# A change to a kernel

A Trainium2 kernel in raw Bass. Each change is traced through the code before it is run; then its result is given, and at the end why.

## The inputs

From the reference program:

~~~python
kernel_name = 'mk_adj_preln_d4_adj_64_9318b7'
~~~

The reference program's inputs, by name, type and shape:

~~~text
x: float32 [4096, 64]
adj: float32 [4096, 4096]
L0_gnn_t: float32 [1]
L1_gnn_W: float32 [2, 128, 64]
L2_gnn_weight: float32 [64, 64]
L2_gnn_bias: float32 [64]
L3_gnn_t: float32 [1]
L3_gnn_B: float32 [64, 64]
L3_gnn_W1: float32 [65, 256]
L3_gnn_b1: float32 [256]
L3_gnn_W2: float32 [256, 64]
L3_gnn_b2: float32 [64]
~~~

## The kernel

This version passes the check below. Parts that the changes do not touch are left out, as marked.

~~~python
from contextlib import ExitStack
import numpy as np
import concourse.bass as bass
from concourse import mybir
ALU = mybir.AluOpType
ACT = mybir.ActivationFunctionType
AX_X = mybir.AxisListType.X
F32 = mybir.dt.float32
F16 = mybir.dt.float16
BF16 = mybir.dt.bfloat16
U16 = mybir.dt.uint16
P = 128
N = 4096
D = 64
NT = N // P
W = 512
NC = N // W
TQ = 4
NQ = NT // TQ
BLK = TQ * W
EPS = 1e-5
PRO_GROUPS = 4
L0, L1A, L1B, L2, L3 = range(5)
SPLIT_SWEEPS = (L0, L1A, L1B, L3)
CACHED = (0, 4)
RINGED = (1, 2, 3, 5, 6, 7)
NR = len(RINGED)
SCALE = 4096.0
UNSCALE = 1.0 / (SCALE * SCALE)
NEIGH = 100
BIT = 128.0
L2_UNSCALE = 2.0 ** (127 - NEIGH) / SCALE
XW = 2 * D + 2
COLS = {}
# ... lines 35 to 39 left out
    _at += _n
NCOLS = _at
LN_STEPS = 5
EPI_LINKS = {L0: 4 + LN_STEPS + 2, L1A: 1, L1B: LN_STEPS + 1, L2: 1 + LN_STEPS + 1, L3: 3}
def loaded(p):
    if p == L0:
        return list(range(NQ))
    return list(reversed(RINGED)) if p == L2 else list(RINGED)
# ... lines 48 to 53 left out
    before = {L1A: 0, L1B: 1, L3: 2}[p]
    return NQ * NC + NR * NC * before + NR * c + RINGED.index(q)
def ring_no(p, c, q):
    return NR * (NC * SPLIT_SWEEPS.index(p) + c) + RINGED.index(q)
def nat_no(p, c, i=0):
    return {L0: c, L1A: 8 + c, L1B: 16 + 2 * c + i, L2: 32 + 3 * c + i, L3: 56 + c}[p]
def tr_no(p, c, i=0):
    return {L1A: c, L1B: 8 + 2 * c + i, L2: 24 + 3 * c + i}[p]
def row_no(p, c):
    return {L0: c, L1B: 8 + c, L2: 16 + c, L3: 24 + c}[p]
def ready_no(p, c):
    return {L0: 0, L2: NC, L3: 2 * NC}[p] + c
def norm_no(p, c):
    return PRO_GROUPS + {L0: 0, L1B: NC, L2: 2 * NC}[p] + c
def link_base(p, c):
    return PROLOGUE_LINKS + sum(NC * EPI_LINKS[k] for k in range(p)) + EPI_LINKS[p] * c
PROLOGUE_LINKS = PRO_GROUPS * (LN_STEPS + 2)
def sweep_steps(eng, step, finish):
    for p in range(5):
        step(p, 0, 0, (p - 1, NC - 1, 1) if p else None)
        start = 1
        if p == L0:
            step(p, 1, 1, (p, 0, 0))
            step(p, 2, 0, (p, 1, 1))
            start = 3
        with eng.Fori(start, NC - 1, 2) as c:
            step(p, c, 1, (p, c - 1, 0))
            step(p, c + 1, 0, (p, c, 1))
        step(p, NC - 1, 1, (p, NC - 2, 0))
    finish((L3, NC - 1, 1))
def gnn_kernel(nc, x_in, adj_in, wts_in, tri_in, out):
    x1_d = nc.dram_tensor("x1_rows", (P, NT * D), F32, kind="Internal").ap()
    x2_d = nc.dram_tensor("x2_rows", (P, NT * D), F32, kind="Internal").ap()
    x3_d = nc.dram_tensor("x3_rows", (P, NT * D), F32, kind="Internal").ap()
    rows_from = {L0: x_in, L1B: x1_d, L2: x2_d, L3: x3_d}
    rows_to = {L0: x1_d, L1B: x2_d, L2: x3_d, L3: out}
    with ExitStack() as ctx:
        def sb(name, shape, dt):
            return ctx.enter_context(nc.sbuf_tensor(name, shape, dt))
        def psum(name, shape, dt):
            return ctx.enter_context(nc.psum_tensor(name, shape, dt))
        def sem(name):
            return ctx.enter_context(nc.semaphore(name))
        cache = sb("cache", [P, NC * 2 * 2 * BLK], F16)
        ring = sb("ring", [P, 2, 2 * BLK], F16)
        land = sb("land", [P, 4, BLK], F32)
        X = [sb(f"X{i}", [P, NT * XW], F16) for i in range(2)]
# ... lines 101 to 107 left out
        natS = sb("natS", [P, 4 * (D + 1)], F32)
        xin = sb("xin", [P, 4 * D], F32)
        zS = sb("zS", [P, 4 * D], F32)
        tS = sb("tS", [P, 4 * D], F32)
        hS = sb("hS", [P, 4 * D], F32)
        rowsum = sb("rowsum", [P, NT], F32)
        st = sb("st", [P, 16], F32)
        var = sb("var", [P, 8], F32)
        rstd = sb("rstd", [P, 8], F32)
        power = sb("power", [P, 8], F32)
        hbias = sb("hbias", [P, 2], F32)
        uS = ring[:, 0, :].bitcast(BF16)
        wS = ring[:, 1, :]
        hidS = land[:, 0, :]
        x_all = cache[:, 15 * 2 * BLK:16 * 2 * BLK].bitcast(F32)
        pro = cache[:, 14 * 2 * BLK:15 * 2 * BLK].bitcast(F32)
        tri_f = cache[:, 13 * 2 * BLK:14 * 2 * BLK].bitcast(F32)
        accA = psum("accA", [P, 2, W], F32)
# ... lines 126 to 134 left out
        nat_done, nat_evac, nat_used = sem("nat_done"), sem("nat_evac"), sem("nat_used")
        tr_done, tr_evac = sem("tr_done"), sem("tr_evac")
        h_ready = sem("h_ready")
        x_ready = sem("x_ready")
        link = sem("link")
        const_ready = sem("const_ready")
        rows_in, rows_out = sem("rows_in"), sem("rows_out")
        rows_used, rows_ready = sem("rows_used"), sem("rows_ready")
        var_ready, rstd_ready = sem("var_ready"), sem("rstd_ready")
        power_ready = sem("power_ready")
# ... lines 145 to 147 left out
        w_used = sem("w_used")
        def wt(name, rows=P, lo=0, hi=None):
            a, b = COLS[name]
            return wts[0:rows, a + lo:(b if hi is None else a + hi)]
        def chunk_tiles(x, c, lo, n):
            v = x[:, bass.ds(c * (4 * XW), 4 * XW)].rearrange("p (t w) -> p t w", w=XW)
            return v[:, :, lo:lo + n]
        def tile(x, t, lo, n):
            return x[:, t * XW + lo:t * XW + lo + n]
        def cached(c, q, part, k=0, n=TQ):
            return cache[:, bass.ds(c * (4 * BLK) + ((q // 4) * 2 + part) * BLK + k * W, n * W)]
        def ringed(r, part, k=0, n=TQ):
            return ring[:, r % 2, part * BLK + k * W:part * BLK + (k + n) * W]
        def rows4(t):
            return t[:, 0:4 * D].rearrange("p (t d) -> p t d", d=D)
        def spread(col):
            return col.rearrange("p (t o) -> p t o", o=1).to_broadcast([P, col.shape[1], D])
        def over_tiles(name):
            return wt(name).rearrange("p (o d) -> p o d", o=1).to_broadcast([P, 4, D])
# ... lines 167 to 172 left out
            def step(p, c, par, before):
                qs = loaded(p)
                for i, q in enumerate(qs):
                    if p == L0:
                        if i >= 4:
                            sp.wait_ge(split_ready, split_no(p, c, q - 4) + 1)
                        elif not (isinstance(c, int) and c == 0):
                            sp.wait_ge(split_ready, split_no(p, c - 1, q + 4) + 1)
                    else:
                        if i >= 3:
                            pp, pc, pq = p, c, qs[i - 3]
                        elif isinstance(c, int) and c == 0:
                            pp, pc = p - 1, NC - 1
                            pq = [b for b in loaded(pp) if b % 4 == q % 4][-1]
                        else:
                            pp, pc, pq = p, c - 1, qs[i + 3]
                        if pp == L2:
                            sp.wait_ge(u_ready, NT * pc + NT - TQ * pq)
                        else:
                            sp.wait_ge(split_ready, split_no(pp, pc, pq) + 1)
                    sp.dma_start(land[:, q % 4, :], adj_in[bass.ds(c * (NQ * P) + q * P, P), :])\
                        .then_inc(landed[q % 4], 16)
            sweep_steps(sp, step, lambda before: None)
        @block.gpsimd
        def _(pool):
            def inverse_root(number, ntile):
                pool.wait_ge(var_ready, number + 1)
                nc.gpsimd.tensor_tensor(rstd[:, 0:ntile], var[:, 0:ntile], power[:, 0:ntile], ALU.pow)\
                    .then_inc(rstd_ready, 1)
            nc.gpsimd.memset(power[:, :], -0.5).then_inc(power_ready, 1)
            pool.wait_ge(power_ready, 1)
            for g in range(PRO_GROUPS):
                inverse_root(g, 8)
            with pool.Fori(0, 3 * NC) as c:
                inverse_root(PRO_GROUPS + c, 4)
        @block.scalar
        def _(act):
            def xin_read(p, c):
                if p == L0:
                    act.wait_ge(rows_used, c + 1)
                else:
                    act.wait_ge(nat_used, nat_no(p, c, 0) + 1)
            def epilogue(at, e):
                p, c, par = e
                if at == 0 and p in rows_from:
                    if not (isinstance(c, int) and c == 0):
                        xin_read(p, c - 1)
                    elif p != L0:
                        xin_read({L1B: L0, L2: L1B, L3: L2}[p], NC - 1)
                    act.dma_start(xin[:, :], rows_from[p][:, bass.ds(c * (4 * D), 4 * D)]).then_inc(rows_in, 16)
                if at == 1:
                    if p == L2:
                        act.wait_ge(w_used, 16 * (c + 1))
                    else:
                        act.wait_ge(ring_done, ring_no(p, c, NQ - 1) + 1)
                    if not (isinstance(c, int) and c == 0 and p == L0):
                        act.wait_ge(nat_done, nat_no(p, c, 0))
                    nc.scalar.activation(accS[:, :], accA[:, par, :], ACT.Copy,
                                         scale=L2_UNSCALE if p == L2 else UNSCALE).then_inc(acc_evac, 1)
                    if p == L0:
                        nc.scalar.activation(accBS[0:D + 2, :], spare[0:D + 2, par, :], ACT.Copy, scale=UNSCALE)\
                            .then_inc(accb_evac, 1)
                    if p in (L1A, L1B):
                        act.wait_ge(tr_done, tr_no(p, c, 0) + 1)
                        nc.scalar.activation(accBS[:, :], tr[:, 0:W // 2].bitcast(F16), ACT.Copy, scale=1.0 / SCALE)\
                            .then_inc(tr_evac, 1)
                if at == 3:
                    n = nat_no(p, c, 0)
                    act.wait_ge(nat_done, n + 1)
                    if not (isinstance(n, int) and n == 0):
                        act.wait_ge(nat_used, n)
                    width = 4 * (D + 1) if p == L0 else 4 * D
                    nc.scalar.activation(natS[:, 0:width], nat[:, 0:width],
                                         ACT.Tanh if p in (L1A, L1B) else ACT.Copy).then_inc(nat_evac, 1)
                if at == 5 and p in (L1B, L2):
                    i = 1 if p == L1B else 0
                    act.wait_ge(tr_done, tr_no(p, c, i) + 1)
                    nc.scalar.activation(accBS[0:D, :], tr[0:D, :], ACT.Copy).then_inc(tr_evac, 1)
                if at == 6 and p in (L1B, L2):
                    n = nat_no(p, c, 1)
                    act.wait_ge(nat_done, n + 1)
                    act.wait_ge(nat_used, n)
                    nc.scalar.activation(natS[:, 0:4 * D], nat[:, 0:4 * D], ACT.Copy, scale=SCALE)\
                        .then_inc(nat_evac, 1)
                if p == L2 and at in (6, 7):
                    h = at - 6
                    act.wait_ge(tr_done, tr_no(p, c, 1 + h) + 1)
                    nc.scalar.activation(hidS[:, h * W:(h + 1) * W], tr[:, :], ACT.Tanh, bias=hbias[:, h:h + 1])\
                        .then_inc(tr_evac, 1)
                if p == L2 and at == 7:
                    n = nat_no(p, c, 2)
                    act.wait_ge(nat_done, n + 1)
                    act.wait_ge(nat_used, n)
                    nc.scalar.activation(natS[:, 0:4 * D], nat[:, 0:4 * D], ACT.Copy).then_inc(nat_evac, 1)
                if at == 7 and p in rows_to:
                    if p == L1B:
                        act.wait_ge(nat_used, nat_no(p, c, 0) + 1)
                    else:
                        act.wait_ge(rows_ready, ready_no(p, c) + 1)
                    act.dma_start(rows_to[p][:, bass.ds(c * (4 * D), 4 * D)], zS[:, :]).then_inc(rows_out, 16)
            def main(p, c, par, b):
                if p == L2:
                    for pair in (2 * b, 2 * b + 1):
                        act.wait_ge(tri_done, 16 * c + pair + 1)
                        if pair >= 4 or not (isinstance(c, int) and c == 0):
                            act.wait_ge(w_used, 16 * c + pair - 3)
                        k = pair % 2
                        nc.scalar.activation(wS[:, (pair % 4) * 2 * W:(pair % 4 + 1) * 2 * W].bitcast(U16),
                                             spare[:, 2 * k:2 * k + 2, :].rearrange("p a b -> p (a b)"), ACT.Relu)\
                            .then_inc(w_ready, 1)
                    return
                q = b
                if q not in loaded(p):
                    return
                s = NC * p + c
                act.wait_ge(landed[q % 4], (slot_use(p, s, q) + 1) * 16)
                if p == L0 and q in CACHED:
                    hi = cached(c, q, 0)
                else:
                    n = ring_no(p, c, q)
                    if not (isinstance(n, int) and n < 2):
                        act.wait_ge(ring_done, n - 1)
                    if p == L3 and isinstance(c, int) and c == 0 and q == RINGED[1]:
                        act.wait_ge(w_used, 16 * NC)
                    hi = ringed(RINGED.index(q), 0)
                nc.scalar.activation(hi, land[:, q % 4, :], ACT.Copy, scale=SCALE).then_inc(hi_ready, 1)
            def step(p, c, par, before):
                early = p == L2 and isinstance(c, int) and c == 0
                if early:
                    for b in range(NQ):
                        epilogue(b, before)
                for b in range(NQ):
                    main(p, c, par, b)
                    if before and not early:
                        epilogue(b, before)
            def finish(before):
                for b in range(NQ):
                    epilogue(b, before)
                act.wait_ge(rows_out, 16 * 4 * NC)
            act.wait_ge(const_ready, 1)
            sweep_steps(act, step, finish)
        @block.vector
        def _(dve):
            class Links:
                def __init__(self, base):
                    self.base, self.n = base, 0
                def wait(self):
                    dve.wait_ge(link, self.base + self.n)
                def __call__(self, ins):
                    ins.then_inc(link, 1)
                    self.n += 1
                    self.wait()
            def layernorm(L, z, t, s0, ntile, number):
                s1, s2 = st[:, 0:ntile], st[:, 8:8 + ntile]
                zv = z.rearrange("p (t d) -> p t d", d=D)
                tv = t.rearrange("p (t d) -> p t d", d=D)
                qv = s0.rearrange("p (t d) -> p t d", d=D)
                L(nc.vector.tensor_reduce(s1, zv, AX_X, ALU.add))
                L(nc.vector.scalar_tensor_tensor(out=tv, in0=spread(s1), scalar=-1.0 / D, in1=zv,
                                                 op0=ALU.mult, op1=ALU.add))
                L(nc.vector.tensor_tensor(qv, tv, tv, ALU.mult))
                L(nc.vector.tensor_reduce(s2, qv, AX_X, ALU.add))
                nc.vector.tensor_scalar(var[:, 0:ntile], s2, D * EPS, None, ALU.add).then_inc(var_ready, 1)
                dve.wait_ge(rstd_ready, number + 1)
                L(nc.vector.tensor_tensor(tv, tv, spread(rstd[:, 0:ntile]), ALU.mult))
            def epilogue(at, e):
                p, c, par = e
                nv = rows4(natS)
                nxt = X[(p + 1) % 2]
                hi, lo = (chunk_tiles(nxt, c, 2, D), chunk_tiles(nxt, c, 2 + D, D)) if p != L3 else (None, None)
                here = X[p % 2]
                mine = (chunk_tiles(here, c, 2, D), chunk_tiles(here, c, 2 + D, D))
                if at == 4:
                    L = Links(link_base(p, c))
                    k = None if p == L1A else row_no(p, c)
                    n = nat_no(p, c, 0)
                    dve.wait_ge(nat_evac, n + 1)
                    if p != L1A:
                        dve.wait_ge(rows_in, (k + 1) * 16)
                        if not (isinstance(k, int) and k == 0):
                            dve.wait_ge(rows_out, k * 16)
                    if p == L0:
                        n5 = natS[:, 0:4 * (D + 1)].rearrange("p (t d) -> p t d", d=D + 1)
                        agg = n5[:, :, 0:D]
                        L(nc.vector.tensor_tensor(rows4(hS), mine[0], mine[1], ALU.add))
                        L(nc.vector.tensor_tensor(rows4(tS), rows4(hS), agg, ALU.mult))
                        L(nc.vector.tensor_reduce(st[:, 0:4], rows4(tS), AX_X, ALU.add))
                        nc.vector.tensor_copy(rowsum[:, bass.ds(c * 4, 4)].rearrange("p (t o) -> p t o", o=1),
                                              n5[:, :, D:D + 1]).then_inc(nat_used, 1)
                        L(nc.vector.tensor_scalar(st[:, 8:12], st[:, 0:4], -0.01 / SCALE, 1.0, ALU.mult, ALU.add))
                        nc.vector.scalar_tensor_tensor(out=tS[:, :], in0=hS[:, :], scalar=-0.1 / SCALE,
                                                       in1=xin[:, :], op0=ALU.mult, op1=ALU.add).then_inc(rows_used, 1)
                        dve.wait_ge(rows_used, k + 1)
                        nc.vector.tensor_tensor(rows4(zS), rows4(tS), spread(st[:, 8:12]), ALU.add)\
                            .then_inc(rows_ready, 1)
                        dve.wait_ge(rows_ready, ready_no(p, c) + 1)
                        layernorm(L, zS[:, :], tS[:, :], hS[:, :], 4, norm_no(p, c))
                        L(nc.vector.tensor_scalar(hS[:, :], tS[:, :], 0.0, 8.0 * SCALE, ALU.max, ALU.mult))
                        L(nc.vector.tensor_copy(hi, rows4(hS)))
                        nc.vector.tensor_tensor(lo, rows4(hS), hi, ALU.subtract).then_inc(x_ready, 1)
                    elif p == L1A:
                        nc.vector.tensor_scalar(hS[:, :], natS[:, 0:4 * D], SCALE, None, ALU.mult).then_inc(nat_used, 1)
                        dve.wait_ge(nat_used, n + 1)
                        L(nc.vector.tensor_copy(hi, rows4(hS)))
                        nc.vector.tensor_tensor(lo, rows4(hS), hi, ALU.subtract).then_inc(x_ready, 1)
                    elif p == L1B:
                        nc.vector.tensor_tensor(zS[:, :], xin[:, :], natS[:, 0:4 * D], ALU.add).then_inc(nat_used, 1)
                        dve.wait_ge(nat_used, n + 1)
                        layernorm(L, zS[:, :], tS[:, :], hS[:, :], 4, norm_no(p, c))
                        nc.vector.tensor_scalar(hS[:, :], tS[:, :], 0.0, 8.0, ALU.max, ALU.mult).then_inc(h_ready, 1)
                    elif p == L2:
                        nc.vector.tensor_tensor(tS[:, :], xin[:, :], natS[:, 0:4 * D], ALU.add).then_inc(nat_used, 1)
                        dve.wait_ge(nat_used, n + 1)
                        L(nc.vector.tensor_tensor(rows4(zS), rows4(tS), over_tiles("bias"), ALU.add))
                        layernorm(L, zS[:, :], tS[:, :], hS[:, :], 4, norm_no(p, c))
                        nc.vector.tensor_scalar(hS[:, :], tS[:, :], 0.0, 8.0, ALU.max, ALU.mult).then_inc(h_ready, 1)
                    else:
                        L(nc.vector.tensor_tensor(rows4(hS), mine[0], mine[1], ALU.add))
                        L(nc.vector.tensor_scalar(st[:, 0:4], rowsum[:, bass.ds(c * 4, 4)], -1.0 / SCALE, None, ALU.mult))
                        L(nc.vector.tensor_tensor(rows4(tS), rows4(hS), spread(st[:, 0:4]), ALU.mult))
                        nc.vector.tensor_tensor(hS[:, :], xin[:, :], natS[:, 0:4 * D], ALU.add).then_inc(nat_used, 1)
                        dve.wait_ge(nat_used, n + 1)
                        nc.vector.tensor_tensor(zS[:, :], hS[:, :], tS[:, :], ALU.add).then_inc(rows_ready, 1)
                if at == 7 and p in (L1B, L2):
                    L = Links(link_base(p, c) + EPI_LINKS[p] - 1)
                    dve.wait_ge(nat_evac, nat_no(p, c, 1) + 1)
                    L(nc.vector.tensor_copy(hi, rows4(natS)))
                    nc.vector.tensor_tensor(lo, rows4(natS), hi, ALU.subtract).then_inc(nat_used, 1)
                if at == 7 and p == L2:
                    dve.wait_ge(nat_evac, nat_no(p, c, 2) + 1)
                    nc.vector.tensor_tensor(tS[:, :], zS[:, :], natS[:, 0:4 * D], ALU.add).then_inc(nat_used, 1)
                    dve.wait_ge(nat_used, nat_no(p, c, 2) + 1)
                    nc.vector.tensor_tensor(rows4(zS), rows4(tS), over_tiles("b2"), ALU.add).then_inc(rows_ready, 1)
            def main(p, c, par, b):
                if p == L2:
                    q = NQ - 1 - b
                    if q not in CACHED:
                        dve.wait_ge(landed[q % 4], (slot_use(p, NC * p + c, q) + 1) * 16)
                    for i in range(TQ):
                        k = TQ - 1 - i
                        t = TQ * b + i
                        src = cached(c, q, 0, k, 1) if q in CACHED else land[:, q % 4, k * W:(k + 1) * W]
                        u = uS[:, (t % 8) * W:(t % 8 + 1) * W]
                        if t >= 8 or not (isinstance(c, int) and c == 0):
                            dve.wait_ge(tri_done, 16 * c + (t - 7) // 2 + 1)
                        if t == 0:
                            nc.vector.tensor_scalar(u, src, 0.0, None, ALU.not_equal).then_inc(u_ready, 1)
                        else:
                            dve.wait_ge(u_ready, NT * c + t)
                            prev = uS[:, ((t - 1) % 8) * W:((t - 1) % 8 + 1) * W]
                            nc.vector.scalar_tensor_tensor(out=u, in0=src, scalar=0.0, in1=prev,
                                                           op0=ALU.not_equal, op1=ALU.add).then_inc(u_ready, 1)
                    return
                q = b
                if q not in loaded(p):
                    return
                n = split_no(p, c, q)
                dve.wait_ge(hi_ready, n + 1)
                if p == L0 and q in CACHED:
                    hi, lo = cached(c, q, 0), cached(c, q, 1)
                else:
                    hi, lo = ringed(RINGED.index(q), 0), ringed(RINGED.index(q), 1)
                nc.vector.scalar_tensor_tensor(out=lo, in0=land[:, q % 4, :], scalar=SCALE, in1=hi,
                                               op0=ALU.mult, op1=ALU.subtract).then_inc(split_ready, 1)
            def step(p, c, par, before):
                early = p == L2 and isinstance(c, int) and c == 0
                first = p == L0 and isinstance(c, int) and c == 0
                if early:
                    for b in range(NQ):
                        epilogue(b, before)
                for b in range(NQ):
                    if first and b % 2 == 0:
                        prologue_group(b // 2)
                    main(p, c, par, b)
                    if before and not early:
                        epilogue(b, before)
            def finish(before):
                for b in range(NQ):
                    epilogue(b, before)
            def prologue_group(g):
                L = Links(g * (LN_STEPS + 2))
                n = 8 * D
                z, t, s0 = x_all[:, g * n:(g + 1) * n], pro[:, 0:n], pro[:, n:2 * n]
                layernorm(L, z, t, s0, 8, g)
                L(nc.vector.tensor_scalar(s0, t, 0.0, 8.0 * SCALE, ALU.max, ALU.mult))
                v = X[0][:, g * 8 * XW:(g + 1) * 8 * XW].rearrange("p (t w) -> p t w", w=XW)
                sv = s0.rearrange("p (t d) -> p t d", d=D)
                L(nc.vector.tensor_copy(v[:, :, 2:2 + D], sv))
                nc.vector.tensor_tensor(v[:, :, 2 + D:2 + 2 * D], sv, v[:, :, 2:2 + D], ALU.subtract)\
                    .then_inc(x_ready, 1)
            dve.wait_ge(wts_in_s, 16)
            dve.wait_ge(tri_in_s, 16)
            dve.wait_ge(x_in_s, 16)
            nc.vector.tensor_copy(ident16[:, :], wt("ident"))
            nc.vector.tensor_copy(triA[:, :], tri_f[:, 0:P])
# ... lines 468 to 472 left out
            nc.vector.scalar_tensor_tensor(out=hbias[:, :], in0=wt("w1t"), scalar=wt("t"), in1=wt("b1"),
                                           op0=ALU.mult, op1=ALU.add).then_inc(const_ready, 1)
            sweep_steps(dve, step, finish)
        @block.tensor
        def _(pe):
            def nat_free(n):
                if not (isinstance(n, int) and n == 0):
                    pe.wait_ge(nat_evac, n)
            def tr_free(n):
                if not (isinstance(n, int) and n == 0):
                    pe.wait_ge(tr_evac, n)
            def acc_ordinal(p, c):
                return NC * p + c
            def epilogue(at, e):
# ... lines 487 to 495 left out
                if at == 1:
# ... lines 497 to 506 left out
                    elif p in (L1A, L1B):
                        pe.wait_ge(tr_evac, tr_no(p, c, 0) + 1)
                        k = 0 if p == L1A else 1
                        for j in range(4):
# ... lines 511 to 516 left out
                            last = nc.tensor.matmul(nat[:, j * D:(j + 1) * D], accS[:, j * P:(j + 1) * P],
                                                    wt("joinA", P, 0, D), start=True, stop=True)
                    last.then_inc(nat_done, 1)
                if at == 4 and p in (L1B, L2):
                    n = tr_no(p, c, 1 if p == L1B else 0)
                    tr_free(n)
                    pe.wait_ge(h_ready, 8 * (p - L1B) + c + 1)
                    for j in range(4):
                        last = nc.tensor.matmul(tr[0:D, j * P:(j + 1) * P], hS[:, j * D:(j + 1) * D], wt("ident"),
                                                start=True, stop=True)
                    last.then_inc(tr_done, 1)
                if at == 5 and p in (L1B, L2):
                    n = nat_no(p, c, 1)
                    nat_free(n)
                    pe.wait_ge(tr_evac, tr_no(p, c, 1 if p == L1B else 0) + 1)
                    w = wt("l2w" if p == L1B else "bT", D)
                    for j in range(4):
                        last = nc.tensor.matmul(nat[:, j * D:(j + 1) * D], accBS[0:D, j * P:(j + 1) * P], w,
                                                start=True, stop=True)
                    last.then_inc(nat_done, 1)
                if at in (5, 6) and p == L2:
                    h = at - 5
                    n = tr_no(p, c, 1 + h)
                    tr_free(n)
                    nc.tensor.matmul(tr[:, :], wt("w1", D, h * P, (h + 1) * P), accBS[0:D, :], start=True, stop=True)\
                        .then_inc(tr_done, 1)
                if at == 7 and p == L2:
                    n = nat_no(p, c, 2)
                    nat_free(n)
                    pe.wait_ge(tr_evac, tr_no(p, c, 2) + 1)
                    for j in range(4):
                        for h in range(2):
                            last = nc.tensor.matmul(nat[:, j * D:(j + 1) * D],
                                                    hidS[:, h * W + j * P:h * W + (j + 1) * P],
                                                    wt("w2", P, h * D, (h + 1) * D), start=(h == 0), stop=(h == 1))
                    last.then_inc(nat_done, 1)
            def main(p, c, par, b):
                x = X[p % 2]
                if p == L2:
                    for pair in (2 * b, 2 * b + 1):
                        triangle(c, pair)
                        if pair >= 2:
                            weigh(c, par, pair - 2)
                    return
                q = b
                inring = q in RINGED
                if q in loaded(p):
                    pe.wait_ge(split_ready, split_no(p, c, q) + 1)
                if isinstance(c, int) and c == 0:
                    if p == L3:
                        pe.wait_ge(nat_used, nat_no(L2, q, 1) + 1)
                    else:
                        pe.wait_ge(x_ready, q // 2 + 1 if p == L0 else PRO_GROUPS + NC * (p - 1) + q + 1)
                for k in range(TQ):
                    t = TQ * q + k
# ... lines 572 to 600 left out
            def weigh(c, par, pair):
                pe.wait_ge(w_ready, 16 * c + pair + 1)
                for i in range(2):
                    t = 2 * pair + i
                    w = wS[:, ((pair % 4) * 2 + i) * W:((pair % 4) * 2 + i + 1) * W].bitcast(BF16)
                    last = nc.tensor.matmul(accA[:, par, :], tile(X[L2 % 2], NT - 1 - t, 2, 2 * D), w,
                                            start=(t == 0), stop=(t == NT - 1))
                last.then_inc(w_used, 1)
            def step(p, c, par, before):
                early = p == L2 and isinstance(c, int) and c == 0
                if early:
                    for b in range(NQ):
                        epilogue(b, before)
                    pe.wait_ge(nat_used, nat_no(L1B, NC - 1, 1) + 1)
                s = NC * p + c
                if not (isinstance(c, int) and c < 2 and p == L0):
                    pe.wait_ge(acc_evac, s - 1)
                    if p == L0:
                        pe.wait_ge(accb_evac, s - 1)
                for b in range(NQ):
                    main(p, c, par, b)
                    if before and not early:
                        epilogue(b, before)
                if p == L2:
                    weigh(c, par, 14)
                    weigh(c, par, 15)
            def finish(before):
                for b in range(NQ):
                    epilogue(b, before)
            pe.wait_ge(const_ready, 1)
            sweep_steps(pe, step, finish)
def kernel(x, adj, L0_gnn_t, L1_gnn_W, L2_gnn_weight, L2_gnn_bias, L3_gnn_t, L3_gnn_B, L3_gnn_W1,
# ... lines 633 to 635 left out
    def host(a):
        return np.asarray(a)
# ... lines 638 to 641 left out
    def put(name, a):
        lo, hi = COLS[name]
        wts[0:a.shape[0], lo:hi] = a
# ... lines 645 to 672 left out
    args = [nc.dram_tensor(n, a.shape, mybir.dt.from_np(a.dtype), kind="ExternalInput").ap()
            for n, a in arrays.items()]
    out = nc.dram_tensor("out_rows", (P, NT * D), F32, kind="ExternalOutput").ap()
# ... lines 676 to 680 left out
~~~

## The check

Each version is built for the chip and then run in the instruction-level simulator with its race detector on. The run must end, and the outputs must be finite and agree with the reference within bounds. A version can fail by a data race, a semaphore race, a deadlock, NaN or inf, wrong values, a read of memory that it has not written, or a refusal by the build. The simulator fills memory that was never written with NaN and refuses most reads of bytes that still belong to an earlier tile. The race detector takes semaphore waits and drains, with what follows from them, as order. Queue order serves between TensorE's matmuls and transposes, except in the row-tile case below; on another engine it does not order a compute instruction's write after an earlier compute instruction's read, whatever the distance. It also counts as data races, when nothing orders them, two engines on one PSUM bank and 32-partition quadrant, reads included; two matmuls from different row tiles of one tiling mode into one bank and quadrant; and two Pool instructions in which different Q7 cores both read or both write the same 16 partitions, the cores being counted from each operand's start partition. A wait on an engine's compute instruction covers its earlier compute instructions. Most reads of SBUF or PSUM bytes last written under another tensor's name are refused, padding included.

## Change 1, to the kernel above

~~~diff
--- before.py
+++ after.py
@@ -40,7 +40,7 @@
     _at += _n
 NCOLS = _at
 LN_STEPS = 5
-EPI_LINKS = {L0: 4 + LN_STEPS + 2, L1A: 1, L1B: LN_STEPS + 1, L2: 1 + LN_STEPS + 1, L3: 3}
+EPI_LINKS = {L0: 4 + LN_STEPS, L1A: 0, L1B: LN_STEPS, L2: 1 + LN_STEPS, L3: LN_STEPS + 5}
 def loaded(p):
     if p == L0:
         return list(range(NQ))
@@ -56,18 +56,24 @@
 def ring_no(p, c, q):
     return NR * (NC * SPLIT_SWEEPS.index(p) + c) + RINGED.index(q)
 def nat_no(p, c, i=0):
-    return {L0: c, L1A: 8 + c, L1B: 16 + 2 * c + i, L2: 32 + 3 * c + i, L3: 56 + c}[p]
+    return {L0: c, L1A: 8 + c, L1B: 16 + 2 * c + i, L2: 32 + 2 * c + i, L3: 48 + 2 * c + i}[p]
 def tr_no(p, c, i=0):
-    return {L1A: c, L1B: 8 + 2 * c + i, L2: 24 + 3 * c + i}[p]
+    return {L1A: c, L1B: 8 + 2 * c + i, L2: 24 + c, L3: 32 + 3 * c + i}[p]
 def row_no(p, c):
     return {L0: c, L1B: 8 + c, L2: 16 + c, L3: 24 + c}[p]
 def ready_no(p, c):
-    return {L0: 0, L2: NC, L3: 2 * NC}[p] + c
+    return {L0: 0, L2: NC}[p] + c
+def h_no(p, c):
+    return {L0: 0, L1B: NC, L2: 2 * NC, L3: 3 * NC}[p] + c
+def x_no(p, c):
+    return NC * p + c
 def norm_no(p, c):
-    return PRO_GROUPS + {L0: 0, L1B: NC, L2: 2 * NC}[p] + c
+    return PRO_GROUPS + {L0: 0, L1B: NC, L2: 2 * NC, L3: 3 * NC}[p] + c
 def link_base(p, c):
     return PROLOGUE_LINKS + sum(NC * EPI_LINKS[k] for k in range(p)) + EPI_LINKS[p] * c
 PROLOGUE_LINKS = PRO_GROUPS * (LN_STEPS + 2)
+HT_ACT = {L0: None, L1A: None, L1B: 6, L2: 6, L3: 5}
+HT_PE = {L0: None, L1A: None, L1B: 5, L2: 5, L3: 4}
 def sweep_steps(eng, step, finish):
     for p in range(5):
         step(p, 0, 0, (p - 1, NC - 1, 1) if p else None)
@@ -115,10 +121,12 @@
         var = sb("var", [P, 8], F32)
         rstd = sb("rstd", [P, 8], F32)
         power = sb("power", [P, 8], F32)
+        scale = sb("scale", [P, 1], F32)
         hbias = sb("hbias", [P, 2], F32)
         uS = ring[:, 0, :].bitcast(BF16)
         wS = ring[:, 1, :]
         hidS = land[:, 0, :]
+        yS = land[:, 0, 2 * W:2 * W + 4 * D]
         x_all = cache[:, 15 * 2 * BLK:16 * 2 * BLK].bitcast(F32)
         pro = cache[:, 14 * 2 * BLK:15 * 2 * BLK].bitcast(F32)
         tri_f = cache[:, 13 * 2 * BLK:14 * 2 * BLK].bitcast(F32)
@@ -136,6 +144,7 @@
         tr_done, tr_evac = sem("tr_done"), sem("tr_evac")
         h_ready = sem("h_ready")
         x_ready = sem("x_ready")
+        hi_rows = sem("hi_rows")
         link = sem("link")
         const_ready = sem("const_ready")
         rows_in, rows_out = sem("rows_in"), sem("rows_out")
@@ -199,12 +208,41 @@
                 pool.wait_ge(var_ready, number + 1)
                 nc.gpsimd.tensor_tensor(rstd[:, 0:ntile], var[:, 0:ntile], power[:, 0:ntile], ALU.pow)\
                     .then_inc(rstd_ready, 1)
+            def split_rows(p, c):
+                nxt = X[(p + 1) % 2]
+                hi, lo = chunk_tiles(nxt, c, 2, D), chunk_tiles(nxt, c, 2 + D, D)
+                if p == L0:
+                    pool.wait_ge(h_ready, h_no(p, c) + 1)
+                    v = rows4(hS)
+                elif p == L1A:
+                    pool.wait_ge(x_ready, PRO_GROUPS + x_no(p, c))
+                    pool.wait_ge(nat_evac, nat_no(p, c, 0) + 1)
+                    nc.gpsimd.tensor_tensor(yS[:, :], natS[:, 0:4 * D], scale[:, 0:1].to_broadcast([P, 4 * D]), ALU.mult)\
+                        .then_inc(nat_used, 1)
+                    pool.wait_ge(nat_used, nat_no(p, c, 0) + 1)
+                    v = rows4(yS)
+                else:
+                    pool.wait_ge(nat_evac, nat_no(p, c, 1) + 1)
+                    v = rows4(natS)
+                nc.gpsimd.tensor_copy(hi, v).then_inc(hi_rows, 1)
+                pool.wait_ge(hi_rows, x_no(p, c) + 1)
+                nc.gpsimd.tensor_tensor(lo, v, hi, ALU.subtract)\
+                    .then_inc(x_ready if p in (L0, L1A) else nat_used, 1)
+            def epilogue(e):
+                p, c, par = e
+                if p != L1A:
+                    inverse_root(norm_no(p, c), 4)
+                if p != L3:
+                    split_rows(p, c)
+            def step(p, c, par, before):
+                if before:
+                    epilogue(before)
             nc.gpsimd.memset(power[:, :], -0.5).then_inc(power_ready, 1)
-            pool.wait_ge(power_ready, 1)
+            nc.gpsimd.memset(scale[:, :], SCALE).then_inc(power_ready, 1)
+            pool.wait_ge(power_ready, 2)
             for g in range(PRO_GROUPS):
                 inverse_root(g, 8)
-            with pool.Fori(0, 3 * NC) as c:
-                inverse_root(PRO_GROUPS + c, 4)
+            sweep_steps(pool, step, epilogue)
         @block.scalar
         def _(act):
             def xin_read(p, c):
@@ -244,29 +282,31 @@
                     width = 4 * (D + 1) if p == L0 else 4 * D
                     nc.scalar.activation(natS[:, 0:width], nat[:, 0:width],
                                          ACT.Tanh if p in (L1A, L1B) else ACT.Copy).then_inc(nat_evac, 1)
-                if at == 5 and p in (L1B, L2):
+                if at == HT_ACT[p]:
                     i = 1 if p == L1B else 0
                     act.wait_ge(tr_done, tr_no(p, c, i) + 1)
                     nc.scalar.activation(accBS[0:D, :], tr[0:D, :], ACT.Copy).then_inc(tr_evac, 1)
-                if at == 6 and p in (L1B, L2):
+                if at == 7 and p in (L1B, L2):
                     n = nat_no(p, c, 1)
                     act.wait_ge(nat_done, n + 1)
                     act.wait_ge(nat_used, n)
                     nc.scalar.activation(natS[:, 0:4 * D], nat[:, 0:4 * D], ACT.Copy, scale=SCALE)\
                         .then_inc(nat_evac, 1)
-                if p == L2 and at in (6, 7):
+                if p == L3 and at in (6, 7):
                     h = at - 6
                     act.wait_ge(tr_done, tr_no(p, c, 1 + h) + 1)
                     nc.scalar.activation(hidS[:, h * W:(h + 1) * W], tr[:, :], ACT.Tanh, bias=hbias[:, h:h + 1])\
                         .then_inc(tr_evac, 1)
-                if p == L2 and at == 7:
-                    n = nat_no(p, c, 2)
+                if p == L3 and at == 7:
+                    n = nat_no(p, c, 1)
                     act.wait_ge(nat_done, n + 1)
                     act.wait_ge(nat_used, n)
                     nc.scalar.activation(natS[:, 0:4 * D], nat[:, 0:4 * D], ACT.Copy).then_inc(nat_evac, 1)
                 if at == 7 and p in rows_to:
                     if p == L1B:
                         act.wait_ge(nat_used, nat_no(p, c, 0) + 1)
+                    elif p == L3:
+                        act.wait_ge(nat_used, nat_no(p, c, 1) + 1)
                     else:
                         act.wait_ge(rows_ready, ready_no(p, c) + 1)
                     act.dma_start(rows_to[p][:, bass.ds(c * (4 * D), 4 * D)], zS[:, :]).then_inc(rows_out, 16)
@@ -322,87 +362,109 @@
                     ins.then_inc(link, 1)
                     self.n += 1
                     self.wait()
-            def layernorm(L, z, t, s0, ntile, number):
-                s1, s2 = st[:, 0:ntile], st[:, 8:8 + ntile]
-                zv = z.rearrange("p (t d) -> p t d", d=D)
-                tv = t.rearrange("p (t d) -> p t d", d=D)
-                qv = s0.rearrange("p (t d) -> p t d", d=D)
-                L(nc.vector.tensor_reduce(s1, zv, AX_X, ALU.add))
-                L(nc.vector.scalar_tensor_tensor(out=tv, in0=spread(s1), scalar=-1.0 / D, in1=zv,
+            def centre(L, z, t, s0, ntile):
+                zv, tv, qv = (a.rearrange("p (t d) -> p t d", d=D) for a in (z, t, s0))
+                L(nc.vector.tensor_reduce(st[:, 0:ntile], zv, AX_X, ALU.add))
+                L(nc.vector.scalar_tensor_tensor(out=tv, in0=spread(st[:, 0:ntile]), scalar=-1.0 / D, in1=zv,
                                                  op0=ALU.mult, op1=ALU.add))
                 L(nc.vector.tensor_tensor(qv, tv, tv, ALU.mult))
-                L(nc.vector.tensor_reduce(s2, qv, AX_X, ALU.add))
-                nc.vector.tensor_scalar(var[:, 0:ntile], s2, D * EPS, None, ALU.add).then_inc(var_ready, 1)
+            def variance(L, s0, ntile):
+                L(nc.vector.tensor_reduce(st[:, 8:8 + ntile], s0.rearrange("p (t d) -> p t d", d=D), AX_X, ALU.add))
+                nc.vector.tensor_scalar(var[:, 0:ntile], st[:, 8:8 + ntile], D * EPS, None, ALU.add)\
+                    .then_inc(var_ready, 1)
+            def norm_relu(L, t, h, ntile, number, scale):
+                tv = t.rearrange("p (t d) -> p t d", d=D)
                 dve.wait_ge(rstd_ready, number + 1)
                 L(nc.vector.tensor_tensor(tv, tv, spread(rstd[:, 0:ntile]), ALU.mult))
+                return nc.vector.tensor_scalar(h, t, 0.0, scale * float(np.sqrt(D)), ALU.max, ALU.mult)
+            links = {}
             def epilogue(at, e):
                 p, c, par = e
-                nv = rows4(natS)
-                nxt = X[(p + 1) % 2]
-                hi, lo = (chunk_tiles(nxt, c, 2, D), chunk_tiles(nxt, c, 2 + D, D)) if p != L3 else (None, None)
-                here = X[p % 2]
-                mine = (chunk_tiles(here, c, 2, D), chunk_tiles(here, c, 2 + D, D))
-                if at == 4:
-                    L = Links(link_base(p, c))
-                    k = None if p == L1A else row_no(p, c)
-                    n = nat_no(p, c, 0)
-                    dve.wait_ge(nat_evac, n + 1)
-                    if p != L1A:
-                        dve.wait_ge(rows_in, (k + 1) * 16)
-                        if not (isinstance(k, int) and k == 0):
-                            dve.wait_ge(rows_out, k * 16)
-                    if p == L0:
-                        n5 = natS[:, 0:4 * (D + 1)].rearrange("p (t d) -> p t d", d=D + 1)
-                        agg = n5[:, :, 0:D]
-                        L(nc.vector.tensor_tensor(rows4(hS), mine[0], mine[1], ALU.add))
-                        L(nc.vector.tensor_tensor(rows4(tS), rows4(hS), agg, ALU.mult))
+                if at == 0:
+                    links[0] = Links(link_base(p, c))
+                L = links[0]
+                n0 = nat_no(p, c, 0)
+                if p == L1A:
+                    return
+                k = row_no(p, c)
+                def sums_in():
+                    dve.wait_ge(nat_evac, n0 + 1)
+                def rows_in_sbuf():
+                    dve.wait_ge(rows_in, (k + 1) * 16)
+                def rows_written():
+                    if not (isinstance(k, int) and k == 0):
+                        dve.wait_ge(rows_out, k * 16)
+                if p == L0:
+                    n5 = natS[:, 0:4 * (D + 1)].rearrange("p (t d) -> p t d", d=D + 1)
+                    here = X[L0 % 2]
+                    if at == 3:
+                        sums_in()
+                        if not (isinstance(c, int) and c == 0):
+                            dve.wait_ge(x_ready, PRO_GROUPS + c)
+                        L(nc.vector.tensor_tensor(rows4(hS), chunk_tiles(here, c, 2, D),
+                                                  chunk_tiles(here, c, 2 + D, D), ALU.add))
+                        L(nc.vector.tensor_tensor(rows4(tS), rows4(hS), n5[:, :, 0:D], ALU.mult))
                         L(nc.vector.tensor_reduce(st[:, 0:4], rows4(tS), AX_X, ALU.add))
                         nc.vector.tensor_copy(rowsum[:, bass.ds(c * 4, 4)].rearrange("p (t o) -> p t o", o=1),
                                               n5[:, :, D:D + 1]).then_inc(nat_used, 1)
+                    if at == 4:
                         L(nc.vector.tensor_scalar(st[:, 8:12], st[:, 0:4], -0.01 / SCALE, 1.0, ALU.mult, ALU.add))
+                        rows_in_sbuf()
+                        rows_written()
                         nc.vector.scalar_tensor_tensor(out=tS[:, :], in0=hS[:, :], scalar=-0.1 / SCALE,
                                                        in1=xin[:, :], op0=ALU.mult, op1=ALU.add).then_inc(rows_used, 1)
                         dve.wait_ge(rows_used, k + 1)
                         nc.vector.tensor_tensor(rows4(zS), rows4(tS), spread(st[:, 8:12]), ALU.add)\
                             .then_inc(rows_ready, 1)
+                    if at == 5:
                         dve.wait_ge(rows_ready, ready_no(p, c) + 1)
-                        layernorm(L, zS[:, :], tS[:, :], hS[:, :], 4, norm_no(p, c))
-                        L(nc.vector.tensor_scalar(hS[:, :], tS[:, :], 0.0, 8.0 * SCALE, ALU.max, ALU.mult))
-                        L(nc.vector.tensor_copy(hi, rows4(hS)))
-                        nc.vector.tensor_tensor(lo, rows4(hS), hi, ALU.subtract).then_inc(x_ready, 1)
-                    elif p == L1A:
-                        nc.vector.tensor_scalar(hS[:, :], natS[:, 0:4 * D], SCALE, None, ALU.mult).then_inc(nat_used, 1)
-                        dve.wait_ge(nat_used, n + 1)
-                        L(nc.vector.tensor_copy(hi, rows4(hS)))
-                        nc.vector.tensor_tensor(lo, rows4(hS), hi, ALU.subtract).then_inc(x_ready, 1)
-                    elif p == L1B:
-                        nc.vector.tensor_tensor(zS[:, :], xin[:, :], natS[:, 0:4 * D], ALU.add).then_inc(nat_used, 1)
-                        dve.wait_ge(nat_used, n + 1)
-                        layernorm(L, zS[:, :], tS[:, :], hS[:, :], 4, norm_no(p, c))
-                        nc.vector.tensor_scalar(hS[:, :], tS[:, :], 0.0, 8.0, ALU.max, ALU.mult).then_inc(h_ready, 1)
-                    elif p == L2:
+                        centre(L, zS[:, :], tS[:, :], hS[:, :], 4)
+                    if at == 6:
+                        variance(L, hS[:, :], 4)
+                    if at == 7:
+                        norm_relu(L, tS[:, :], hS[:, :], 4, norm_no(p, c), SCALE).then_inc(h_ready, 1)
+                elif p in (L1B, L2):
+                    if at == 3:
+                        sums_in()
+                        rows_in_sbuf()
+                        rows_written()
+                        new = zS if p == L1B else tS
+                        nc.vector.tensor_tensor(new[:, :], xin[:, :], natS[:, 0:4 * D], ALU.add).then_inc(nat_used, 1)
+                        dve.wait_ge(nat_used, n0 + 1)
+                        if p == L2:
+                            nc.vector.tensor_tensor(rows4(zS), rows4(tS), over_tiles("bias"), ALU.add)\
+                                .then_inc(rows_ready, 1)
+                            dve.wait_ge(rows_ready, ready_no(p, c) + 1)
+                        centre(L, zS[:, :], tS[:, :], hS[:, :], 4)
+                    if at == 4:
+                        variance(L, hS[:, :], 4)
+                    if at == 5:
+                        norm_relu(L, tS[:, :], hS[:, :], 4, norm_no(p, c), 1.0).then_inc(h_ready, 1)
+                else:
+                    if at == 1:
+                        rows_in_sbuf()
+                        dve.wait_ge(tr_evac, tr_no(p, c, 0))
+                        centre(L, xin[:, :], tS[:, :], hS[:, :], 4)
+                    if at == 2:
+                        variance(L, hS[:, :], 4)
+                    if at == 3:
+                        norm_relu(L, tS[:, :], hS[:, :], 4, norm_no(p, c), 1.0).then_inc(h_ready, 1)
+                    if at == 4:
+                        here = X[L3 % 2]
+                        L(nc.vector.tensor_scalar(st[:, 0:4], rowsum[:, bass.ds(c * 4, 4)], -1.0 / SCALE, None,
+                                                  ALU.mult))
+                        L(nc.vector.tensor_tensor(rows4(tS), chunk_tiles(here, c, 2, D),
+                                                  chunk_tiles(here, c, 2 + D, D), ALU.add))
+                        L(nc.vector.tensor_tensor(rows4(yS), rows4(tS), spread(st[:, 0:4]), ALU.mult))
+                        sums_in()
                         nc.vector.tensor_tensor(tS[:, :], xin[:, :], natS[:, 0:4 * D], ALU.add).then_inc(nat_used, 1)
-                        dve.wait_ge(nat_used, n + 1)
-                        L(nc.vector.tensor_tensor(rows4(zS), rows4(tS), over_tiles("bias"), ALU.add))
-                        layernorm(L, zS[:, :], tS[:, :], hS[:, :], 4, norm_no(p, c))
-                        nc.vector.tensor_scalar(hS[:, :], tS[:, :], 0.0, 8.0, ALU.max, ALU.mult).then_inc(h_ready, 1)
-                    else:
-                        L(nc.vector.tensor_tensor(rows4(hS), mine[0], mine[1], ALU.add))
-                        L(nc.vector.tensor_scalar(st[:, 0:4], rowsum[:, bass.ds(c * 4, 4)], -1.0 / SCALE, None, ALU.mult))
-                        L(nc.vector.tensor_tensor(rows4(tS), rows4(hS), spread(st[:, 0:4]), ALU.mult))
-                        nc.vector.tensor_tensor(hS[:, :], xin[:, :], natS[:, 0:4 * D], ALU.add).then_inc(nat_used, 1)
-                        dve.wait_ge(nat_used, n + 1)
-                        nc.vector.tensor_tensor(zS[:, :], hS[:, :], tS[:, :], ALU.add).then_inc(rows_ready, 1)
-                if at == 7 and p in (L1B, L2):
-                    L = Links(link_base(p, c) + EPI_LINKS[p] - 1)
-                    dve.wait_ge(nat_evac, nat_no(p, c, 1) + 1)
-                    L(nc.vector.tensor_copy(hi, rows4(natS)))
-                    nc.vector.tensor_tensor(lo, rows4(natS), hi, ALU.subtract).then_inc(nat_used, 1)
-                if at == 7 and p == L2:
-                    dve.wait_ge(nat_evac, nat_no(p, c, 2) + 1)
-                    nc.vector.tensor_tensor(tS[:, :], zS[:, :], natS[:, 0:4 * D], ALU.add).then_inc(nat_used, 1)
-                    dve.wait_ge(nat_used, nat_no(p, c, 2) + 1)
-                    nc.vector.tensor_tensor(rows4(zS), rows4(tS), over_tiles("b2"), ALU.add).then_inc(rows_ready, 1)
+                        dve.wait_ge(nat_used, n0 + 1)
+                        L(nc.vector.tensor_tensor(tS[:, :], tS[:, :], yS[:, :], ALU.add))
+                        L(nc.vector.tensor_tensor(rows4(yS), rows4(tS), over_tiles("b2"), ALU.add))
+                    if at == 7:
+                        rows_written()
+                        dve.wait_ge(nat_evac, nat_no(p, c, 1) + 1)
+                        nc.vector.tensor_tensor(zS[:, :], yS[:, :], natS[:, 0:4 * D], ALU.add).then_inc(nat_used, 1)
             def main(p, c, par, b):
                 if p == L2:
                     q = NQ - 1 - b
@@ -453,8 +515,9 @@
                 L = Links(g * (LN_STEPS + 2))
                 n = 8 * D
                 z, t, s0 = x_all[:, g * n:(g + 1) * n], pro[:, 0:n], pro[:, n:2 * n]
-                layernorm(L, z, t, s0, 8, g)
-                L(nc.vector.tensor_scalar(s0, t, 0.0, 8.0 * SCALE, ALU.max, ALU.mult))
+                centre(L, z, t, s0, 8)
+                variance(L, s0, 8)
+                L(norm_relu(L, t, s0, 8, g, SCALE))
                 v = X[0][:, g * 8 * XW:(g + 1) * 8 * XW].rearrange("p (t w) -> p t w", w=XW)
                 sv = s0.rearrange("p (t d) -> p t d", d=D)
                 L(nc.vector.tensor_copy(v[:, :, 2:2 + D], sv))
@@ -517,15 +580,15 @@
                             last = nc.tensor.matmul(nat[:, j * D:(j + 1) * D], accS[:, j * P:(j + 1) * P],
                                                     wt("joinA", P, 0, D), start=True, stop=True)
                     last.then_inc(nat_done, 1)
-                if at == 4 and p in (L1B, L2):
+                if at == HT_PE[p]:
                     n = tr_no(p, c, 1 if p == L1B else 0)
                     tr_free(n)
-                    pe.wait_ge(h_ready, 8 * (p - L1B) + c + 1)
+                    pe.wait_ge(h_ready, h_no(p, c) + 1)
                     for j in range(4):
                         last = nc.tensor.matmul(tr[0:D, j * P:(j + 1) * P], hS[:, j * D:(j + 1) * D], wt("ident"),
                                                 start=True, stop=True)
                     last.then_inc(tr_done, 1)
-                if at == 5 and p in (L1B, L2):
+                if at == 6 and p in (L1B, L2):
                     n = nat_no(p, c, 1)
                     nat_free(n)
                     pe.wait_ge(tr_evac, tr_no(p, c, 1 if p == L1B else 0) + 1)
@@ -534,14 +597,14 @@
                         last = nc.tensor.matmul(nat[:, j * D:(j + 1) * D], accBS[0:D, j * P:(j + 1) * P], w,
                                                 start=True, stop=True)
                     last.then_inc(nat_done, 1)
-                if at in (5, 6) and p == L2:
+                if at in (5, 6) and p == L3:
                     h = at - 5
                     n = tr_no(p, c, 1 + h)
                     tr_free(n)
                     nc.tensor.matmul(tr[:, :], wt("w1", D, h * P, (h + 1) * P), accBS[0:D, :], start=True, stop=True)\
                         .then_inc(tr_done, 1)
-                if at == 7 and p == L2:
-                    n = nat_no(p, c, 2)
+                if at == 7 and p == L3:
+                    n = nat_no(p, c, 1)
                     nat_free(n)
                     pe.wait_ge(tr_evac, tr_no(p, c, 2) + 1)
                     for j in range(4):
@@ -550,13 +613,15 @@
                                                     hidS[:, h * W + j * P:h * W + (j + 1) * P],
                                                     wt("w2", P, h * D, (h + 1) * D), start=(h == 0), stop=(h == 1))
                     last.then_inc(nat_done, 1)
-            def main(p, c, par, b):
+            def main(p, c, par, b, before):
                 x = X[p % 2]
                 if p == L2:
                     for pair in (2 * b, 2 * b + 1):
                         triangle(c, pair)
                         if pair >= 2:
                             weigh(c, par, pair - 2)
+                        elif before[0] == L2:
+                            weigh(before[1], before[2], 14 + pair)
                     return
                 q = b
                 inring = q in RINGED
@@ -617,13 +682,13 @@
                     pe.wait_ge(acc_evac, s - 1)
                     if p == L0:
                         pe.wait_ge(accb_evac, s - 1)
+                if p == L3 and isinstance(c, int) and c == 0:
+                    for pair in (14, 15):
+                        weigh(before[1], before[2], pair)
                 for b in range(NQ):
-                    main(p, c, par, b)
+                    main(p, c, par, b, before)
                     if before and not early:
                         epilogue(b, before)
-                if p == L2:
-                    weigh(c, par, 14)
-                    weigh(c, par, 15)
             def finish(before):
                 for b in range(NQ):
                     epilogue(b, before)
~~~

### Trace

**Step 1. Hunks in order.**
- `EPI_LINKS` becomes L0 9, L1A 0, L1B 5, L2 6, L3 10 (with `LN_STEPS` 5). This feeds `link_base`, and so every wait on semaphore `link` in the epilogues.
- `nat_no`, `tr_no`, `ready_no` and `norm_no` are renumbered. `h_no`, `x_no`, `HT_ACT` and `HT_PE` are new.
- `scale` [P,1] is new. `yS` is a view of `land` slot 0, columns 1024 to 1279. Semaphore `hi_rows` is new.
- Pool gains `split_rows`, which writes X and yS and increments `nat_used`, `x_ready` and `hi_rows`. It now walks `sweep_steps`.
- Scalar: the h-transpose evacuation shifts, and the MLP moves from L2 to L3.
- Vector: `layernorm` is cut into `centre`, `variance` and `norm_relu`, and the epilogues spread over `at`. L3 recomputes the norm.
- PE: the transposes and MLP move, and weigh 14 and 15 slip into the next step.

**Step 2. Is yS free of live data?** `hidS` is columns 0 to 1023 of slot 0 and yS starts at 1024. Slot 0 is loaded only for q = 0 and 4, and `loaded` gives those only in L0. The L1A Pool write waits `nat_evac` ≥ 9 + c, which lies behind the L0 splits. Before each rewrite, `pool.wait_ge(x_ready, PRO_GROUPS + x_no(p, c))` asks 12 for c = 0 and 19 for c = 7, so the previous `lo` read is over. `scale` is memset and covered by `power_ready` ≥ 2.

**Step 3. Can different increments meet a `nat_used` wait?** The numbers are L0 0-7, L1A 8-15, L1B 16-31, L2 32-47, L3 48-63. Vector and Pool both increment. Each increment follows a `nat_evac` that Scalar issues only after `act.wait_ge(nat_used, n)`, so the increments form a single chain. For `x_ready`, the four prologue increments come from Vector, then Pool starts after `h_ready` ≥ 1, which Vector raises later. That is also ordered.

**Step 4. Do the transposed-tile and h numbers agree?** `tr_no`: L1A 0-7, L1B 8-23, L2 24-31, L3 32-55, contiguous. `h_no`: 0-7, 8-15, 16-23, 24-31, with one Vector increment per epilogue of L0, L1B, L2 and L3. PE waits `h_no + 1`. For L3 c = 0, transposes at 4 use number 32, Scalar evacuates at 5, w1 uses 33 and 34 at 5 and 6, and nat follows at 7. These match.

**Step 5. Does the delayed weigh jam the ring of w?** For c = 1, PE b = 0 runs triangle 0, weigh(0,14), triangle 1, weigh(0,15). Scalar pair 0 waits `w_used` ≥ 13 and pair 1 waits 14; both need only weighs 12 and 13 of chunk 0, done in the old step at b = 7. Pair 2 waits 15, given by PE b = 0. The accA copy at 1 waits `w_used` ≥ 16. For L3 c = 0, both weighs precede main, and q = 2 waits `w_used` ≥ 128. `triangle` is not printed.

**Step 6. Are the removed Vector row waits replaced?** L3 now calls `rows_written` only at 7, where zS is written. x3 chunk 0 was covered by `rows_out` ≥ 17·16 in L2 chunk 1. Chunk 7 is covered by ≥ 24·16 in L3 chunk 0, long before it is reloaded. xin is released by `nat_used` at 4, an instruction after the `centre` read. hS in L3 is guarded by `dve.wait_ge(tr_evac, tr_no(p, c, 0))`.

**Step 7. Does each epilogue issue as many link increments as `EPI_LINKS` says?** `Links` starts at `link_base(p, c)`, and each `L(...)` increments `link` once, then waits for base + n. `centre` has three `L(` calls, `variance` one, `norm_relu` one, making 5 = `LN_STEPS`. The `var` write increments `var_ready` only.
- Prologue: 5, plus `L(norm_relu(...))`, plus the copy, is 7 per group, 28 in all. `PROLOGUE_LINKS` is 4·7 = 28.
- L0: three at 3, one at 4, five in the norm, is 9. The table says 9.
- L1A: returns at once, 0. The table says 0.
- L1B: 5. The table says 5.
- L3: five in the norm, three before the sum, two after, is 10. The table says 10.
- L2: at 3 the first add increments `nat_used`. The bias add is no longer inside `L(`; it reads `nc.vector.tensor_tensor(rows4(zS), rows4(tS), over_tiles("bias"), ALU.add)` with `.then_inc(rows_ready, 1)`. The norm then gives 5, and at 7 Vector does nothing for L2. Total 5, but the table says `L2: 1 + LN_STEPS`, 6.

**Step 8. What does the surplus one do?** `link_base(L2, 0)` = 28 + 72 + 0 + 40 = 140. The real count at that point is 28 + 72 + 40 = 140 as well. Chunk 0 of L2 waits for 141 to 145, each met, and leaves `link` = 145. For chunk 1, `link_base(L2, 1)` = 140 + 6 = 146. Its first call, `L(nc.vector.tensor_reduce(...))` in `centre`, raises `link` to 146, then `self.wait()` asks `link` ≥ 146 + 1 = 147. Only Vector increments `link` in the printed code, through `Links.__call__`, and the Vector queue is stopped at this wait.

**Step 9. Could any other increment supply it?** Omitted lines within the Vector block sit at the constant set-up (468 to 472), before the sweeps. A hidden link increment there would have disturbed the passing version: its prologue base started at 0, and its own L2 count of one bias add, five norm steps and one `hi` copy, 7, matched its table exactly. Nothing later can add one either, since every later increment is behind the stopped wait.

**Step 10. What stands still after that?** Vector never reaches L2 chunk 1's `variance`, so Pool sits at `var_ready`. PE at 5 never gets `h_ready` ≥ 18, and Scalar halts behind `tri_done` and `tr_done`. Outputs are never written. The Trainium skill's page on debugging hangs names an unsatisfiable semaphore wait as a usual kernel-level cause.

**Step 11. Is anything met sooner?** Up to L2 chunk 0 the chains of steps 2 to 6 hold. The last L1B epilogue runs early, and PE waits `nat_used` ≥ 32, raised by Pool's `lo` of chunk 7. New Pool operands are all SBUF, so no PSUM rule is touched. `scale[:, 0:1].to_broadcast` supplies one value per partition across 256 columns, which looks legal. tS in L2 is rewritten only after `nat_evac`, which lies behind PE's `h_ready` wait, so no race appears there.

**Step 12. Weighing.** The link miscount in L2 is certain on every schedule: the table reserves six, the code issues five, and chunk 1 waits for 147 with 146 reached. No earlier race or refusal was found. The forecast is a run that stops with Vector waiting for ever in the L2 sweep's second epilogue.

Verdict before the run: it deadlocks (chance of passing: 3 in 100).

### Result

The version deadlocked.

~~~text
DeadlockException: Deadlock detected!
simulate(): machine quiescent with 7 timeline(s) still parked — deadlock:
  Core 0: DVE waits for an instruction of its own.
  The program has branches, so an instruction said to be still to come may never run.
  Core 0: DVE is stuck at I-4032 (TensorScalarPtr, kernel.py:368): link (Sem120) is 146 and must be >= 147. DVE I-3721 (TensorReduce, kernel.py:367) adds 1 on each pass of its loop, and DVE is stuck in that loop at I-4032; 59 more instructions would add to it.
  Core 0: SP is stuck at I-8522 (FusedRegOps, just before kernel.py:202): u_ready (Sem129) is 80 and must be >= 84. DVE I-3578 (TensorScalarPtr, kernel.py:481) adds 1 on each pass of its loop, and DVE is stuck in that loop at I-4032; 95 more instructions would add to it.
  Core 0: PL is stuck at I-1232 (TensorTensor, kernel.py:209): var_ready (Sem126) is 21 and must be >= 22. DVE I-3768 (TensorScalarPtr, kernel.py:373) adds 1 on each pass of its loop, and DVE is stuck in that loop at I-4032; 7 more instructions would add to it.
  Core 0: PE is stuck at I-7483 (RegisterAlu, just before kernel.py:660): u_ready (Sem129) is 80 and must be >= 82. DVE I-3578 (TensorScalarPtr, kernel.py:481) adds 1 on each pass of its loop, and DVE is stuck in that loop at I-4032; 95 more instructions would add to it.
  Core 0: ACT is stuck at I-2238 (EventSemaphore, just before kernel.py:320): tri_done (Sem130) is 40 and must be >= 41. PE I-7122 (Matmult, kernel.py:663) adds 1 on each pass of its loop, and PE is stuck in that loop at I-7483; 47 more instructions would add to it.
~~~

## Trying a fix

Steps 7 and 8 found this fault. DVE's line shows link at 146 with 147 required: `link_base(L2, 1)` is 146, but chunk 0 ended at 145. `EPI_LINKS` must give L2 5, because its bias add increments `rows_ready`; the other entries match their calls.

~~~diff
--- before.py
+++ after.py
@@ -41,5 +41,5 @@
 NCOLS = _at
 LN_STEPS = 5
-EPI_LINKS = {L0: 4 + LN_STEPS, L1A: 0, L1B: LN_STEPS, L2: 1 + LN_STEPS, L3: LN_STEPS + 5}
+EPI_LINKS = {L0: 4 + LN_STEPS, L1A: 0, L1B: LN_STEPS, L2: LN_STEPS, L3: LN_STEPS + 5}
 def loaded(p):
     if p == L0:
~~~

With 5 reserved, L2 chunk c starts at 140 + 5c and asks for exactly what its calls supply; L3 starts at 180, which eight L2 epilogues reach. The bias add keeps its own wait on `rows_ready`. No wait is dropped. The remaining risk is a fault first reached after L2 chunk 1, in the delayed weighs or in L3's use of `yS`, `hS` and `zS`; their printed waits appear to cover them, so a pass is likely. Chance of passing: 88 in 100.

The patched version passed the check.

The pass confirms that L2 chunk 1 gets past its first `link` wait and that the run ends with values in bounds; the patched version was not run on a chip. The patch cures the fault: it corrects a count and leaves every instruction and wait in place, adding no order and giving up no overlap or part of the change. The printed calls show no other entry of `EPI_LINKS` to mend.

## Why change 1 failed

The rule comes from the code: each `link_base` must equal the number of `link` increments made before it. An entry that is too large puts a wait ahead of an increment that stands behind it in the same queue.

Before the change, the L2 entry counted the bias add, the five norm steps and the `hi` copy, and Vector issued all seven through `L(...)`, so the base of each later chunk was true.

The wait is unsatisfiable in the program itself, a cause of kernel hangs that the Trainium skill's page on debugging hangs names, so a chip would hang too (not run).

The trace in hindsight. The forecast was right, and by the real cause. Steps 7 and 8 decided it.

Step 10 is false where it says "PE at 5 never gets `h_ready` ≥ 18": PE does not get that far. It is stuck with `u_ready` at 80 and 82 needed, since Vector stopped in the epilogue at 3, after 64 increments for chunks 0 and 1 and 16 in the step for chunk 2. Step 10 is also wrong to name `tr_done` for Scalar: ACT is stuck on `tri_done`, 40 with 41 needed, at block 4 of that step, and the L2 epilogue waits on `tr_done` only at 6.

Step 5 left `triangle` unseen, and step 9 argued about the left-out set-up lines. The 146 in the message settles the latter, and the pass of the patched version settles the doubts of steps 2 to 6 and 11 for this check.

To carry over. When a rewrite moves instructions out of or into a counted chain whose wait values come from a table of counts per epilogue, recount the increments of every entry and compute the base of the second trip as well as the first.
